# A change to a kernel

A Trainium2 kernel in raw Bass. Each change is traced through the code before it is run; then its result is given, and at the end why.

## The inputs

From the reference program:

~~~python
kernel_name = 'mk_sandwich_d2_jaxref_r8_9b1127'
~~~

The reference program's inputs, by name, type and shape:

~~~text
L0_attn_x: float32 [2, 512, 512]
L0_attn_in_proj_w: float32 [18560, 512]
L0_attn_conv_w: float32 [10240, 1, 4]
L0_attn_conv_b: float32 [10240]
L0_attn_dt_bias: float32 [128]
L0_attn_A_log: float32 [128]
L0_attn_D: float32 [128]
L0_attn_norm_w: float32 [8192]
L0_attn_out_proj_w: float32 [512, 8192]
L0_ffn_gate_q: int32 [1792, 512]
L0_ffn_gate_absmax: float32 [14336]
L0_ffn_up_q: int32 [1792, 512]
L0_ffn_up_absmax: float32 [14336]
L0_ffn_down_q: int32 [512, 1792]
L0_ffn_down_absmax: float32 [14336]
L1_attn_wq: float32 [512, 4096]
L1_attn_wk: float32 [512, 1024]
L1_attn_wv: float32 [512, 1024]
L1_attn_wo: float32 [4096, 512]
L1_ffn_W: float32 [512, 512]
L1_ffn_w_scale: float32 []
L1_ffn_b: float32 [512]
L1_ffn_b_scale: float32 []
~~~

## The kernel

This version passes the check below. Parts that the changes do not touch are left out, as marked.

~~~python
from contextlib import ExitStack
import numpy as np
import concourse.bass as bass
from concourse import mybir
F32 = mybir.dt.float32
I32 = mybir.dt.int32
ACT = mybir.ActivationFunctionType
ALU = mybir.AluOpType
AX = mybir.AxisListType
P = 128
B, S, D = 2, 512, 512
T = B * S
NT = T // P
KD = D // P
BT_ = S // P
EPS = 1e-5
H, HP, NS, G, TAPS = 128, 64, 128, 8, 4
INTER = H * HP
GH = H // G
GC = GH * HP
GT = GC // P
# ... lines 22 to 30 left out
QH, KVH, HD = 32, 8, 128
QG = QH // KVH
# ... lines 33 to 35 left out
class Signal:
    def __init__(self, sem):
        self.sem, self.base = sem, 0
class Kernel:
# ... lines 40 to 45 left out
    def sem(self, name):
        return self.whole.enter_context(self.nc.semaphore(name))
    def keep(self, name, shape, dt=F32):
        return self.whole.enter_context(self.nc.sbuf_tensor(name, shape, dt))
# ... lines 50 to 53 left out
def constants_block(k):
# ... lines 55 to 57 left out
    with nc.Block() as block:
        @block.gpsimd
        def _(pool):
            pool.memset(k.ident[:, :], 0.0).then_inc(ident_zero, 1)
            pool.memset(k.causal[:, :], 1.0).then_inc(mask_one, 1)
            pool.wait_ge(ident_zero, 1)
            pool.affine_select(out=k.ident[:, :], in_=k.ident[:, :], compare_op=ALU.not_equal, fill=1.0,
                               base=0, pattern=[[-1, P]], channel_multiplier=1).then_inc(ident_done, 1)
            pool.wait_ge(mask_one, 1)
            pool.affine_select(out=k.causal[:, :], in_=k.causal[:, :], compare_op=ALU.is_ge, fill=0.0,
                               base=0, pattern=[[1, P]], channel_multiplier=-1).then_inc(mask_done, 1)
def norm_block(k, name, y, x_src, x, out=None, turned=None):
# ... lines 70 to 73 left out
    with ExitStack() as ctx:
        sb = lambda n, shape: ctx.enter_context(nc.sbuf_tensor(f"{name}_{n}", shape, F32))
# ... lines 76 to 89 left out
        def _(sp):
            if from_dram:
                sp.dma_start(res[:, :, :], x_src.rearrange("(t p) d -> p t d", p=P)).then_inc(x_in.sem, 16)
            if out is not None:
                for t in range(NT):
                    sp.wait_ge(x_new.sem, x_new.base + t + 1)
                    sp.dma_start(rows(out, t), x[:, t, :]).then_inc(x_out.sem, 16)
                sp.wait_ge(x_out.sem, x_out.base + 16 * NT)
        @block.vector
        def _(dve):
            dve.memset(eps[:, :], EPS).then_inc(eps_set.sem, 1)
            if y is not None:
                for t in range(NT):
                    dve.bn_stats(st[:, t, :], y[:, t, :]).then_inc(stats.sem, 1)
                for t in range(NT):
                    dve.wait_ge(stats.sem, stats.base + t + 1)
                    dve.bn_aggr(mv[:, t, :], st[:, t, :]).then_inc(mom.sem, 1)
                dve.wait_ge(root.sem, root.base + 1)
                dve.reciprocal(rs[:, :], sd[:, :]).then_inc(inv.sem, 1)
                dve.wait_ge(inv.sem, inv.base + 1)
                for t in range(NT):
                    dve.tensor_scalar(y[:, t, :], y[:, t, :], mv[:, t, 0:1], rs[:, t:t + 1],
                                      ALU.subtract, ALU.mult).then_inc(shift.sem, 1)
            if from_dram:
                dve.wait_ge(x_in.sem, x_in.base + 16)
            for t in range(NT):
                if y is not None:
                    dve.wait_ge(shift.sem, shift.base + t + 1)
                    dve.tensor_tensor(x[:, t, :], res[:, t, :], y[:, t, :], ALU.add).then_inc(x_new.sem, 1)
                    dve.wait_ge(x_new.sem, x_new.base + t + 1)
                if turned is not None:
                    dve.bn_stats(st2[:, t, :], x[:, t, :]).then_inc(stats2.sem, 1)
            if turned is not None:
                for t in range(NT):
                    dve.wait_ge(stats2.sem, stats2.base + t + 1)
                    dve.bn_aggr(mv2[:, t, :], st2[:, t, :]).then_inc(mom2.sem, 1)
                dve.wait_ge(root2.sem, root2.base + 1)
                dve.reciprocal(rs2[:, :], sd2[:, :]).then_inc(inv2.sem, 1)
                dve.wait_ge(inv2.sem, inv2.base + 1)
                for t in range(NT):
                    if t >= 2:
                        dve.wait_ge(turned_s.sem, turned_s.base + t - 1)
                    dve.tensor_scalar(xn[:, t % 2, :], x[:, t, :], mv2[:, t, 0:1], rs2[:, t:t + 1],
                                      ALU.subtract, ALU.mult).then_inc(normed.sem, 1)
        @block.scalar
        def _(act):
            act.wait_ge(eps_set.sem, eps_set.base + 1)
            if y is not None:
                act.wait_ge(mom.sem, mom.base + NT)
                act.activation(sd[:, :], mv[:, :, 1], ACT.Sqrt, bias=eps[:, 0:1]).then_inc(root.sem, 1)
            if turned is not None:
                act.wait_ge(mom2.sem, mom2.base + NT)
                act.activation(sd2[:, :], mv2[:, :, 1], ACT.Sqrt, bias=eps[:, 0:1]).then_inc(root2.sem, 1)
                for t in range(NT):
                    act.wait_ge(turned_s.sem, turned_s.base + t + 1)
                    act.activation(turned[:, :, t * P:(t + 1) * P], pt[t % 2][:, :, :],
                                   ACT.Copy).then_inc(moved.sem, 1)
        @block.tensor
        def _(pe):
            if turned is None:
                return
            for t in range(NT):
                pe.wait_ge(normed.sem, normed.base + t + 1)
                if t >= 2:
                    pe.wait_ge(moved.sem, moved.base + t - 1)
                for c in range(KD):
                    last = pe.transpose(pt[t % 2][:, c, :], xn[:, t % 2, c * P:(c + 1) * P], k.ident[:, :])
# ... lines 157 to 166 left out
    for signal, count in counts.items():
        signal.base += count
def decay_block(k, xT):
# ... lines 170 to 176 left out
    with ExitStack() as ctx:
        sb = lambda n, shape: ctx.enter_context(nc.sbuf_tensor(n, shape, F32))
        w = sb("wdt", [P, KD, H])
        bias = sb("dt_bias", [H, 1])
# ... lines 181 to 197 left out
        def _(sp):
            sp.dma_start(w[:, :, :], dr["w_dt"]).then_inc(w_in, 16)
            sp.dma_start(bias[:, :], dr["dt_bias"]).then_inc(s_in, 16)
# ... lines 201 to 221 left out
        def _(pe):
# ... lines 223 to 229 left out
            for n in range(2 * NT):
# ... lines 231 to 233 left out
                pe.transpose(pt[n % 2][:, 0:H], src[:, (n % NT) * P:(n % NT + 1) * P],
                             k.ident[:, :]).then_inc(turn_s, 1)
            pe.wait_ge(tok_s, 2 * NT - 1)
            pe.transpose(pt[0][0:NT, 0:H], ac[:, P - 1:T:P], k.ident[:, :]).then_inc(last_s, 1)
        @block.scalar
        def _(act):
            act.wait_ge(s_in, 32)
            for b in range(B):
                act.wait_ge(proj, b + 1)
                act.activation(v[:, b * S:(b + 1) * S], pd[:, b, :], ACT.Identity,
                               bias=bias[:, 0:1]).then_inc(v_s, 1)
# ... lines 245 to 247 left out
            act.activation(va[:, :], va[:, :], ACT.Exp, scale=-1.0).then_inc(e_s, 1)
            act.activation(aneg[:, :], alog[:, :], ACT.Exp).then_inc(a_s, 1)
            act.wait_ge(e_s, 1)
            act.wait_ge(one_s, 1)
            act.activation(va[:, :], va[:, :], ACT.Ln, bias=ones[:, 0:1]).then_inc(l_s, 1)
            for n in range(2 * NT):
                act.wait_ge(turn_s, n + 1)
                dst = ac_tok[:, n, :] if n < NT else small[:, 0, n - NT, :]
                act.activation(dst, pt[n % 2][:, 0:H], ACT.Copy).then_inc(tok_s, 1)
            act.wait_ge(last_s, 1)
            act.activation(lastT[:, :], pt[0][0:NT, 0:H], ACT.Copy).then_inc(lastT_s, 1)
            act.wait_ge(tok_s, 2 * NT)
            act.activation(small[:, 1, :, :], ac_tok[:, :, :], ACT.Exp).then_inc(ea_s, 1)
            act.wait_ge(last_in, 16)
            act.activation(small[:, 3, :, :], lastB[:, :, :], ACT.Exp).then_inc(eal_s, 1)
            act.wait_ge(dif_s, 1)
            act.activation(dec_tok, dec_tok, ACT.Exp).then_inc(dec_s, 1)
        @block.vector
        def _(dve):
            dve.memset(ones[:, :], 1.0).then_inc(one_s, 1)
            dve.wait_ge(l_s, 1)
            dve.scalar_tensor_tensor(out=dt[:, :], in0=v[:, :], scalar=0.0, in1=va[:, :],
                                     op0=ALU.max, op1=ALU.add).then_inc(sp_s, 1)
# ... lines 271 to 273 left out
            dve.tensor_scalar(aneg[:, :], aneg[:, :], -1.0, None, ALU.mult).then_inc(na_s, 1)
            dve.wait_ge(dt_s, 1)
            dve.wait_ge(na_s, 1)
            dve.tensor_scalar(ad[:, :], dt[:, :], aneg[:, 0:1], None, ALU.mult).then_inc(ad_s, 1)
            dve.wait_ge(ad_s, 1)
            dve.wait_ge(one_s, 1)
            for c in range(NT):
                cs = slice(c * P, (c + 1) * P)
                dve.tensor_tensor_scan(ac[:, cs], ones[:, :], ad[:, cs], 0.0,
                                       ALU.mult, ALU.add).then_inc(scan_s, 1)
# ... lines 284 to 286 left out
def mamba_block(k, xT, acc):
    nc, dr = k.nc, k.dram
    HALF = GC // 512
# ... lines 290 to 293 left out
    OFFS = NT - B
    assert CT % RING == 0
    w_in = [k.sem(f"w_in{i}") for i in range(RING)]
    (cw_in, wg_in, wo_in, sm_in, wo_scaled, proj, tap, taps, conv, silu, hs_turned, hs_moved) = map(k.sem, (
        "conv_w_in", "w_gate_in", "w_out_in", "decay_small_in", "w_out_scaled", "projected",
        "own_tap", "tap_chain", "convolved", "silu_done", "hs_turned", "hs_moved"))
    (rows_in0, rows_in1, diffed, exped, cb, cbm, mready, gate_mm, gate_silu, off_mm, off_scaled, xch_s, xdec_s, skip_s,
     base_s, st_mm, st_dec, st_new, diag_mm, y_s, g_s, sq_s, g_turned, g_moved, out_mm, out_moved,
     var_s, root_s, inv_s, acc_s, sm_eps, zero_acc) = map(k.sem, (
        "rows_in0", "rows_in1", "decay_diffed", "decay_exped", "cb_done", "cb_masked", "mix_ready", "gate_done",
        "gate_silu", "off_done", "off_scaled", "x_dt", "x_dt_decayed", "skip_done", "base_done", "state_done",
        "state_decayed", "state_new", "diag_done", "y_done", "g_done", "squared", "g_turned", "g_moved",
        "out_done", "out_moved", "var_eps", "group_root", "group_inverse", "acc_added", "m_eps_set", "acc_zeroed"))
    rows_in = [rows_in0, rows_in1]
    with ExitStack() as ctx:
        sb = lambda n, shape: ctx.enter_context(nc.sbuf_tensor(n, shape, F32))
        ring = sb("ring", [P, RING, KD, P])
        cw = sb("cw", [P, CT, TAPS + 1])
        tmp = sb("tmp", [P, TMP, 512])
        hs = sb("hs", [P, NT, GC])
        BTt = sb("BTt", [P, T])
        CTt = sb("CTt", [P, T])
        Btok = sb("Btok", [P, NT, NS])
        wgate = sb("wgate", [P, KD, GC])
        wout = sb("wout", [P, GT, D])
        normw = sb("normw", [P, GT])
        small = sb("msmall", [P, 5, NT, GH])
        skip = sb("skip", [P, GH])
        mix = sb("mix", [P, 2, GH, P])
        cbs = sb("cbs", [P, P])
        sg = sb("sg", [P, GC])
# ... lines 325 to 331 stand in the diff
        ss = sb("ss", [P, NT])
        rr = sb("rr", [P, NT])
        eps = sb("m_eps", [P, 1])
        bank = [ctx.enter_context(nc.psum_tensor(f"mb{i}", [P, 512], F32)) for i in range(8)]
        block = ctx.enter_context(nc.Block())
        per = lambda ap: ap.rearrange("p (h c) -> p h c", c=HP)
        heads = lambda n, c: spread(small[:, n, c, :], HP)
        DT_, EA, DEC, EAL, AC = range(5)
        half = lambda ap, n: ap[:, n * 512:(n + 1) * 512]
        hh = lambda n: slice(n * 512 // HP, (n + 1) * 512 // HP)
        @block.sync
        def _(sp):
            def decay_rows(g, c):
                if c >= 2:
# ... lines 346 to 348 left out
            with sp.Fori(0, G) as g:
                sp.wait_ge(conv, g * STEPS + 1)
                sp.dma_start(cw[:, :, :], dr["conv"][g]).then_inc(cw_in, 16)
                for i in range(CT):
# ... lines 353 to 357 left out
                    if i == RING - 1:
                        sp.wait_ge(gate_mm, g * NT + NT)
                        sp.dma_start(wgate[:, :, :], dr["w_gate"][g]).then_inc(wg_in, 16)
                        sp.wait_ge(out_mm, g * NT + 1)
                        sp.dma_start(wout[:, :, :], dr["w_out"][g]).then_inc(wo_in, 16)
                        sp.dma_start(normw[:, :], dr["norm_w"][g]).then_inc(wo_in, 16)
                        sp.wait_ge(st_new, g * OFFS + 1)
# ... lines 365 to 372 left out
        def _(pe):
            pe.sem_inc(gate_mm, NT)
            pe.sem_inc(st_mm, 1)
            pe.sem_inc(out_mm, 1)
            pe.sem_inc(diag_mm, 1)
            pe.wait_ge(zero_acc, 1)
            with pe.Fori(0, G) as g:
                pe.wait_ge(out_moved, g * NT + 1)
                pe.wait_ge(st_new, g * OFFS + 1)
                for n in range(STEPS + 2):
# ... lines 383 to 390 left out
                                             xT[:, c, b * S:(b + 1) * S], start=(c == 0), stop=(c == KD - 1))
                        last.then_inc(proj, 1)
                    m = n - 2
                    if m >= B:
                        i, b = m // B, m % B
                        pe.wait_ge(silu, g * STEPS + m + 1)
                        if m >= B + 2:
                            pe.wait_ge(hs_moved, g * TURNS + m - B - 1)
                        src = BTt[:, b * S:(b + 1) * S] if i == 1 else tmp[:, m % TMP, :]
                        for c in range(BT_):
                            last = pe.transpose(bank[4 + m % 2][:, c * P:(c + 1) * P],
                                                src[:, c * P:(c + 1) * P], k.ident[:, :])
                        last.then_inc(hs_turned, 1)
                pe.wait_ge(hs_moved, (g + 1) * TURNS)
# ... lines 405 to 416 stand in the diff
                    for t in range(GT):
                        last = pe.matmul(bank[2][:, :], gT[:, t, :], wout[:, t, :], start=(t == 0), stop=(t == GT - 1))
                    last.then_inc(out_mm, 1)
                pe.wait_ge(silu, (g + 1) * STEPS)
                score(0)
                pe.wait_ge(wg_in, 16 * g + 16)
# ... lines 423 to 430 stand in the diff
                                             half(wgate[:, t, :], n), start=(t == 0), stop=(t == KD - 1))
                    last.then_inc(gate_mm, 1)
# ... lines 433 to 439 stand in the diff
                        last.then_inc(off_mm, 1)
                    if not final:
                        pe.wait_ge(xdec_s, g * OFFS + done + 1)
# ... lines 443 to 466 stand in the diff
                for n in range(STEPS + 3):
                    if n < STEPS:
                        i = n // B
                        act.wait_ge(proj, g * STEPS + n + 1)
                        turned = max(0, n - TMP + 1 - B)
                        if turned:
                            act.wait_ge(hs_turned, g * TURNS + turned)
                        act.activation(tmp[:, n % TMP, :], bank[n % 4][:, :], ACT.Identity,
                                       bias=cw[:, i, TAPS:TAPS + 1], scale=cw[:, i, TAPS - 1:TAPS]).then_inc(tap, 1)
                    m = n - 1
                    if 0 <= m < STEPS:
                        i, b = m // B, m % B
                        act.wait_ge(conv, g * STEPS + m + 2)
                        dst = (CTt, BTt)[i][:, b * S:(b + 1) * S] if i < 2 else tmp[:, m % TMP, :]
                        act.activation(dst, tmp[:, m % TMP, :], ACT.Silu).then_inc(silu, 1)
                    m = n - 3
                    if m >= B:
                        i, b = m // B, m % B
                        act.wait_ge(hs_turned, g * TURNS + m - B + 1)
                        dst = (Btok[:, b * BT_:(b + 1) * BT_, :] if i == 1 else
                               hs[:, b * BT_:(b + 1) * BT_, (i - 2) * P:(i - 1) * P])
                        act.activation(dst, bank[4 + m % 2][:, :].rearrange("p (c n) -> p c n", n=P),
                                       ACT.Copy).then_inc(hs_moved, 1)
# ... lines 490 to 495 stand in the diff
                    if c:
                        act.wait_ge(g_s, g * NT + c)
                    for n in range(HALF):
                        last = act.activation(half(sg, n), bank[n][:, :], ACT.Silu)
# ... lines 500 to 518 stand in the diff
            with pool.Fori(0, G) as g:
                pool.wait_ge(wo_in, 32 * g + 32)
                for t in range(GT):
                    pool.tensor_tensor(wout[:, t, :], wout[:, t, :], normw[:, t:t + 1].broadcast_to([P, D]),
                                       ALU.mult).then_inc(wo_scaled, 1)
                pool.wait_ge(sm_in, 32 * g + 32)
                pool.wait_ge(hs_moved, (g + 1) * TURNS)
                for c in range(NT):
                    first, final = c % BT_ == 0, c % BT_ == BT_ - 1
                    done = c - c // BT_
                    pool.wait_ge(diag_mm, g * NT + c + 1)
                    pool.tensor_tensor(per(xch[:, :]), per(hs[:, c, :]), heads(DT_, c), ALU.mult).then_inc(xch_s, 1)
                    if not final:
                        pool.wait_ge(xch_s, g * NT + c + 1)
                        pool.wait_ge(st_mm, g * OFFS + done + 1)
                        pool.tensor_tensor(per(xdec[:, :]), per(xch[:, :]), heads(DEC, c), ALU.mult).then_inc(xdec_s, 1)
                    pool.wait_ge(y_s, g * NT + c + 1)
                    pool.tensor_tensor(per(base[:, :]), per(hs[:, c, :]), spread(skip[:, :], HP),
                                       ALU.mult).then_inc(skip_s, 1)
                    if not first:
                        pool.wait_ge(skip_s, g * NT + c + 1)
                        if not final:
                            pool.wait_ge(off_mm, g * OFFS + done)
# ... lines 542 to 548 stand in the diff
            dve.memset(acc[:, :, :], 0.0).then_inc(zero_acc, 1)
            dve.sem_inc(conv, 1)
            dve.sem_inc(st_new, 1)
            dve.sem_inc(y_s, 1)
            dve.wait_ge(zero_acc, 1)
            dve.sem_inc(acc_s, 1)
            with dve.Fori(0, G) as g:
                dve.wait_ge(cw_in, 16 * g + 16)
                for n in range(STEPS):
                    i = n // B
                    dve.wait_ge(tap, g * STEPS + n + 1)
                    for a in range(1, TAPS):
                        if a > 1:
                            dve.wait_ge(taps, g * ((TAPS - 2) * STEPS) + (TAPS - 2) * n + a - 1)
                        ins = dve.scalar_tensor_tensor(
                            out=tmp[:, n % TMP, a:], in0=bank[n % 4][:, 0:512 - a],
                            scalar=cw[:, i, TAPS - 1 - a:TAPS - a], in1=tmp[:, n % TMP, a:],
                            op0=ALU.mult, op1=ALU.add)
# ... lines 567 to 573 left out
                def masked_mix(c):
                    dve.wait_ge(cb, g * NT + c + 1)
                    if c:
                        dve.wait_ge(mready, g * NT + c)
                    dve.tensor_tensor(cbs[:, :], bank[3][:, 0:P], k.causal[:, :], ALU.mult).then_inc(cbm, 1)
                    dve.wait_ge(cbm, g * NT + c + 1)
                    dve.wait_ge(exped, g * NT + c + 1)
                    dve.tensor_tensor(mix[:, c % 2, :, :], mix[:, c % 2, :, :],
                                      cbs[:, :].unsqueeze(1).broadcast_to([P, GH, P]), ALU.mult).then_inc(mready, 1)
                dve.wait_ge(sm_in, 32 * g + 32)
                diff(0)
                masked_mix(0)
                for c in range(NT):
                    first, final = c % BT_ == 0, c % BT_ == BT_ - 1
# ... lines 588 to 593 stand in the diff
                        for n in range(HALF):
                            last = dve.tensor_tensor(per(half(u, n)), per(bank[2 + n][:, :]),
                                                     spread(small[:, EA, c, hh(n)], HP), ALU.mult)
                        last.then_inc(off_scaled, 1)
                    if not final:
                        dve.wait_ge(st_mm, g * OFFS + done + 1 + 1)
                        if not first:
                            dve.wait_ge(st_dec, g * (OFFS - B) + c - 2 * (c // BT_))
                        for n in range(HALF):
                            if first:
                                last = dve.tensor_copy(half(state, n), bank[4 + n][:, :])
                            else:
                                last = dve.tensor_tensor(half(state, n), half(state, n), bank[4 + n][:, :], ALU.add)
                        last.then_inc(st_new, 1)
                    dve.wait_ge(diag_mm, g * NT + c + 2)
                    dve.wait_ge(skip_s, g * NT + c + 1)
                    if not first:
                        dve.wait_ge(base_s, g * OFFS + done)
                    for n in range(HALF):
                        last = dve.tensor_tensor(half(u, n), bank[6 + n][:, :], half(base, n), ALU.add)
                    last.then_inc(y_s, 1)
                    if c + 1 < NT:
# ... lines 616 to 622 stand in the diff
                dve.wait_ge(out_moved, g * NT + NT + 1)
                for c in range(NT):
                    dve.scalar_tensor_tensor(out=acc[:, c, :], in0=outg[:, c, :], scalar=rr[:, c:c + 1],
                                             in1=acc[:, c, :], op0=ALU.mult, op1=ALU.add).then_inc(acc_s, 1)
def ffn_block(k, xT, y):
    nc, dr = k.nc, k.dram
    W3 = 3 * D
    LOW = range(1, 7)
    HIGH = range(9, 16)
    (q_in0, q_in1, a_in0, a_in1, low_m, low_a, high_m, high_a, decoded, scaled, gu_mm, silu_s, h_s, down_mm, y_s) = map(
        k.sem, ("q_in0", "q_in1", "scale_in0", "scale_in1", "low_masked", "low_added", "high_masked",
                "high_added", "decoded", "w_scaled", "gate_up_done", "ffn_silu", "hidden_done", "down_done", "ffn_y"))
    q_in, a_in = [q_in0, q_in1], [a_in0, a_in1]
    with ExitStack() as ctx:
        sb = lambda n, shape, dt=F32: ctx.enter_context(nc.sbuf_tensor(n, shape, dt))
# ... lines 638 to 647 left out
        bank = [ctx.enter_context(nc.psum_tensor(f"fb{i}", [P, 512], F32)) for i in range(8)]
# ... lines 649 to 660 left out
        def _(dve):
            dve.sem_inc(scaled, 4)
            dve.sem_inc(decoded, 1)
            dve.sem_inc(h_s, 4)
            def decode(n, j, e):
# ... lines 666 to 668 left out
                dve.tensor_scalar(low[:, :], q[:, e, :], 0.0, NF4[0], ALU.is_equal, ALU.mult).then_inc(low_a, 1)
                dve.wait_ge(decoded, n + 1)
                dve.tensor_scalar(high[:, :], q[:, e, :], 8.0, NF4[8], ALU.is_equal, ALU.mult).then_inc(high_m, 1)
                for i in range(nh):
                    dve.wait_ge(high_a, n * nh + i + 1)
                    dve.tensor_scalar(hm[:, i % 2, :], q[:, e, :], float(HIGH[i]), NF4[HIGH[i]],
                                      ALU.is_equal, ALU.mult).then_inc(high_m, 1)
                    if i < nl:
                        dve.tensor_scalar(lm[:, i % 2, :], q[:, e, :], float(LOW[i]), NF4[LOW[i]],
                                          ALU.is_equal, ALU.mult).then_inc(low_m, 1)
                        dve.wait_ge(low_m, n * nl + i + 1)
                        dve.wait_ge(low_a, n * (nl + 1) + i + 1)
                        dve.tensor_tensor(low[:, :], low[:, :], lm[:, i % 2, :], ALU.add).then_inc(low_a, 1)
                dve.wait_ge(high_a, n * nh + nh + 2)
                dve.wait_ge(low_a, (n + 1) * (nl + 1))
                dve.tensor_tensor(low[:, :], low[:, :], high[:, :], ALU.add).then_inc(decoded, 1)
# ... lines 685 to 687 left out
                dve.tensor_tensor(wgu[:, e, :], low[:, 0:2 * D], am[:, e, 0:2 * D], ALU.mult).then_inc(scaled, 1)
                dve.tensor_tensor(wd[:, bass.ds(n, 1), :].rearrange("p a d -> p (a d)"), low[:, 2 * D:],
                                  am[:, e, 2 * D:], ALU.mult).then_inc(scaled, 1)
            def hidden(n, e):
                for b in range(B):
                    dve.wait_ge(silu_s, 2 * n + b + 1)
                    dve.tensor_tensor(hT[:, bass.ds(n, 1), b * S:(b + 1) * S].rearrange("p a d -> p (a d)"),
                                      bank[4 * e + 2 + b][:, :], sgm[:, b * S:(b + 1) * S],
                                      ALU.mult).then_inc(h_s, 1)
# ... lines 697 to 709 left out
        def _(pool):
            pool.sem_inc(high_a, 2)
            with pool.Fori(0, MT // 2) as j:
                for e in range(2):
                    n = 2 * j + e
                    nh = len(HIGH)
                    for i in range(nh):
                        pool.wait_ge(high_m, n * (nh + 1) + i + 2)
                        pool.wait_ge(high_a, n * nh + i + 2)
                        pool.tensor_tensor(high[:, :], high[:, :], hm[:, i % 2, :], ALU.add).then_inc(high_a, 1)
        @block.tensor
        def _(pe):
            pe.sem_inc(gu_mm, 4)
# ... lines 723 to 741 left out
        def _(act):
# ... lines 743 to 749 left out
            for t in range(0, NT, 2):
                act.wait_ge(down_mm, t + 1)
                act.activation(y[:, t, :], bank[t][:, :], ACT.Copy).then_inc(y_s, 1)
def attention_block(k, xT, acc):
    nc, dr = k.nc, k.dram
    SCALE = float(HD) ** -0.5
    R = (1 + QG) * B
    (table_in, w_in, wo_in, proj, v_mm, v_moved, cosd, sind, roped, acc_zero, sc_mm, masked, maxed, nb_s, exp_s,
     rec_s, norm_s, p_turned, p_moved, pv_mm, o_moved, out_mm, acc_s) = map(k.sem, (
         "rope_in", "qkv_in", "wo_head_in", "qk_projected", "v_done", "v_moved", "cos_done", "sin_done", "roped",
         "attn_acc_zero", "score_done", "score_masked", "score_max", "max_scaled", "score_exp", "sum_inverse",
         "prob_normed", "prob_turned", "prob_moved", "pv_done", "o_moved", "wo_done", "attn_added"))
    with ExitStack() as ctx:
        sb = lambda n, shape: ctx.enter_context(nc.sbuf_tensor(n, shape, F32))
        cos = sb("cos", [P, S])
        sin = sb("sin", [P, S])
        window = sb("window", [P, 2 * P])
        wqkv = sb("wqkv", [P, QG + 2, KD, HD])
        wo = sb("wo", [P, QG, D])
        qk = sb("qk", [P, 1 + QG, T])
# ... lines 770 to 776 stand in the diff
        rc = sb("rc", [P, 2, QG])
        pT = sb("pT", [P, 2, QG, P])
        oT = sb("oT", [P, QG, P])
        duo = [ctx.enter_context(nc.psum_tensor(f"duo{i}", [P, QG, 2 * P], F32)) for i in range(3)]
        pvb = ctx.enter_context(nc.psum_tensor("pvb", [P, 512], F32))
        wob = ctx.enter_context(nc.psum_tensor("wob", [P, 512], F32))
        block = ctx.enter_context(nc.Block())
        def bank(i):
            return duo[i // 2][:, :, :].rearrange("p a b -> p (a b)")[:, i % 2 * 512:(i % 2 + 1) * 512]
        def keys(t):
            return slice(P if t % BT_ == 0 else 0, 2 * P)
        @block.sync
        def _(sp):
            sp.dma_start(cos[:, :], dr["cos"]).then_inc(table_in, 16)
            sp.dma_start(sin[:, :], dr["sin"]).then_inc(table_in, 16)
            sp.dma_start(window[:, :], dr["window"]).then_inc(table_in, 16)
            with sp.Fori(0, KVH) as j:
                sp.wait_ge(v_mm, 2 * j + 1)
                sp.dma_start(wqkv[:, :, :, :], dr["w_qkv"][j]).then_inc(w_in, 16)
                sp.wait_ge(out_mm, NT * j + 1)
                sp.dma_start(wo[:, :, :], dr["w_o"][j]).then_inc(wo_in, 16)
        @block.tensor
        def _(pe):
            pe.sem_inc(v_mm, 1)
            pe.sem_inc(out_mm, 1)
            with pe.Fori(0, KVH) as j:
                pe.wait_ge(w_in, 16 * j + 16)
                pe.wait_ge(acc_s, NT * j + 1)
                for r in range(R):
                    h, b = r // B, r % B
                    if r >= 4:
                        pe.wait_ge(sind, 2 * (R * j + r - 3))
                    for c in range(KD):
                        last = pe.matmul(bank(r % 4), wqkv[:, h, c, :], xT[:, c, b * S:(b + 1) * S],
                                         start=(c == 0), stop=(c == KD - 1))
                    last.then_inc(proj, 1)
                for t in range(NT):
                    for c in range(KD):
                        last = pe.matmul(bank(4 + t // 4)[:, t % 4 * P:(t % 4 + 1) * P], xT[:, c, t * P:(t + 1) * P],
                                         wqkv[:, QG + 1, c, :], start=(c == 0), stop=(c == KD - 1))
                    if t % 4 == 3:
# ... lines 818 to 824 stand in the diff
                            pe.wait_ge(masked, NT * j + t - 1)
                        for h in range(QG):
# ... lines 827 to 859 stand in the diff
            dve.wait_ge(acc_zero, 1)
            dve.sem_inc(acc_s, 1)
            dve.wait_ge(table_in, 48)
            with dve.Fori(0, KVH) as j:
                for r in range(R):
                    h, b = r // B, r % B
                    src, HF = bank(r % 4), HD // 2
                    dve.wait_ge(proj, R * j + r + 1)
                    dve.tensor_tensor(ra[:, r % 2, :], src, cos[:, :], ALU.mult).then_inc(cosd, 1)
                    dve.tensor_tensor(rb[0:HF, r % 2, :], src[HF:HD], sin[HF:HD, :], ALU.mult).then_inc(sind, 1)
                    dve.tensor_tensor(rb[HF:HD, r % 2, :], src[0:HF], sin[0:HF, :], ALU.mult).then_inc(sind, 1)
                    dve.wait_ge(cosd, R * j + r + 1)
# ... lines 872 to 900 stand in the diff
                for n in range(2):
# ... lines 902 to 926 stand in the diff
        "tern_w_in", "tern_b_in", "tern_s_in", "w_max", "b_max", "t_ones_set", "max_turned", "max_over_rows",
        "max_spread", "deltas", "below_done", "above_done", "ternary_done", "bias_done", "tern_mm", "tern_y"))
    with ExitStack() as ctx:
        sb = lambda n, shape: ctx.enter_context(nc.sbuf_tensor(n, shape, F32))
        w = sb("tw", [P, KD, D])
        wn = sb("twn", [P, KD, D])
        bias = sb("tb", [P, D])
        bn = sb("tbn", [P, D])
        scl = sb("tscl", [P, 2])
        mx = sb("tmx", [P, 2])
        row = sb("trow", [1, 1])
        ones = sb("tones", [1, P])
        dl = sb("tdl", [P, 2, 2])
        bank = [ctx.enter_context(nc.psum_tensor(f"tb{i}", [P, 512], F32)) for i in range(4)]
        block = ctx.enter_context(nc.Block())
        @block.sync
        def _(sp):
            sp.dma_start(w[:, :, :], dr["tern_w"]).then_inc(w_in, 16)
            sp.dma_start(bias[:, :], dr["tern_b"].unsqueeze(0).broadcast_to([P, D])).then_inc(b_in, 16)
# ... lines 946 to 948 left out
        def _(dve):
            dve.memset(ones[:, :], 1.0).then_inc(one_s, 1)
            dve.wait_ge(b_in, 16)
            dve.tensor_reduce(mx[:, 1:2], bias[:, :], AX.X, ALU.max, apply_absolute_value=True).then_inc(bmax, 1)
            dve.wait_ge(w_in, 16)
            dve.tensor_reduce(mx[:, 0:1], w[:, :, :].rearrange("p c d -> p (c d)"), AX.X, ALU.max,
                              apply_absolute_value=True).then_inc(wmax, 1)
            dve.wait_ge(turned, 1)
            dve.tensor_reduce(row[:, :], bank[0][0:1, 0:P], AX.X, ALU.max).then_inc(gmax, 1)
            dve.wait_ge(bc_mm, 1)
            dve.wait_ge(bmax, 1)
            for n in range(2):
                for m, sign in enumerate((0.05, -0.05)):
                    src = bank[1][:, 0:1] if n == 0 else mx[:, 1:2]
                    dve.tensor_scalar(dl[:, n, m:m + 1], src, sign, None, ALU.mult).then_inc(delta, 1)
            dve.wait_ge(delta, 4)
            dve.wait_ge(s_in, 32)
            for n, (src, neg, done) in enumerate(((w[:, :, :].rearrange("p c d -> p (c d)"),
                                                   wn[:, :, :].rearrange("p c d -> p (c d)"), ternary),
                                                  (bias[:, :], bn[:, :], bias_s))):
                dve.tensor_scalar(neg, src, dl[:, n, 1:2], scl[:, n:n + 1], ALU.is_lt, ALU.mult).then_inc(below, 1)
                dve.wait_ge(below, n + 1)
                dve.tensor_scalar(src, src, dl[:, n, 0:1], scl[:, n:n + 1], ALU.is_gt, ALU.mult).then_inc(above, 1)
                dve.wait_ge(above, n + 1)
                dve.tensor_tensor(src, src, neg, ALU.subtract).then_inc(done, 1)
            dve.wait_ge(bias_s, 1)
            for t in range(NT):
                dve.wait_ge(mm, t + 1)
                dve.tensor_tensor(y[:, t, :], bank[t % 4][:, :], bias[:, :], ALU.add).then_inc(y_s, 1)
        @block.tensor
        def _(pe):
            pe.wait_ge(wmax, 1)
            pe.transpose(bank[0][0:1, 0:P], mx[:, 0:1], k.ident[:, :]).then_inc(turned, 1)
# ... lines 982 to 992 left out
def build(nc, dram, upto=6):
    k = Kernel(nc, dram)
    with k.whole:
        k.ident = k.keep("ident", [P, P])
# ... lines 997 to 1026 left out
def kernel(**inputs):
# ... lines 1028 to 1033 left out
    tiles = lambda v: [np.stack([v[c0 - INTER + g * NS:c0 - INTER + (g + 1) * NS],
                                 v[b0 - INTER + g * NS:b0 - INTER + (g + 1) * NS]]
                                + [v[g * GC + t * P:g * GC + (t + 1) * P] for t in range(GT)]) for g in range(G)]
    conv = np.concatenate([a["L0_attn_conv_w"][:, 0, :], a["L0_attn_conv_b"][:, None]], axis=1)
    arrays = {
        "x": a["L0_attn_x"].reshape(T, D),
        "w_in": np.stack([np.stack([turned(t) for t in g]) for g in tiles(w_in[hs0:])]),
        "w_gate": np.stack([turned(w_in[g * GC:(g + 1) * GC]) for g in range(G)]),
# ... lines 1042 to 1055 left out
    wq = a["L1_attn_wq"].reshape(KD, P, KVH, QG, HD).transpose(2, 1, 3, 0, 4)
# ... lines 1057 to 1059 left out
    arrays["w_o"] = a["L1_attn_wo"].reshape(KVH, QG, HD, D).transpose(0, 2, 1, 3)
# ... lines 1061 to 1082 left out
~~~

## The check

Each version is built for the chip and then run in the instruction-level simulator with its race detector on. The run must end, and the outputs must be finite and agree with the reference within bounds. A version can fail by a data race, a semaphore race, a deadlock, NaN or inf, wrong values, a read of memory that it has not written, or a refusal by the build. The simulator fills memory that was never written with NaN and refuses most reads of bytes that still belong to an earlier tile.

## Change 1, to the kernel above

~~~diff
--- before.py
+++ after.py
@@ -325,7 +325,7 @@
         xch = sb("xch", [P, GC])
         xdec = sb("xdec", [P, GC])
         state = sb("state", [P, GC])
-        u = sb("u", [P, GC])
+        u2 = sb("u", [P, 2, GC])
         base = sb("base", [P, GC])
         gT = sb("gT", [P, GT, P])
         outg = sb("outg", [P, NT, D])
@@ -405,12 +405,13 @@
                 def score(c):
                     cs = slice(c * P, (c + 1) * P)
                     pe.matmul(bank[3][:, 0:P], BTt[:, cs], CTt[:, cs], start=True, stop=True).then_inc(cb, 1)
-                def project(c):
+                def turn(c):
                     pe.wait_ge(g_s, g * NT + c + 1)
                     for t in range(GT):
                         last = pe.transpose(bank[t // 4][:, (t % 4) * P:(t % 4 + 1) * P],
-                                            u[:, t * P:(t + 1) * P], k.ident[:, :])
+                                            u2[:, c % 2, t * P:(t + 1) * P], k.ident[:, :])
                     last.then_inc(g_turned, 1)
+                def project(c):
                     pe.wait_ge(g_moved, g * NT + c + 1)
                     if c == 0:
                         pe.wait_ge(wo_scaled, (g + 1) * GT)
@@ -423,8 +424,10 @@
                 for c in range(NT):
                     first, final = c % BT_ == 0, c % BT_ == BT_ - 1
                     done = c - c // BT_
-                    if c:
-                        pe.wait_ge(g_moved, g * NT + c)
+                    if c > 1:
+                        pe.wait_ge(g_moved, g * NT + c - 1)
+                    elif c:
+                        pe.wait_ge(gate_silu, g * NT + 1)
                     for n in range(HALF):
                         for t in range(KD):
                             last = pe.matmul(bank[n][:, :], xT[:, t, c * P:(c + 1) * P],
@@ -433,7 +436,8 @@
                     if not first:
                         pe.wait_ge(st_new, g * OFFS + done - 0 + 1)
                         pe.wait_ge(cbm, g * NT + c + 1)
-                        pe.wait_ge(out_moved, g * NT + c + 1)
+                        if c > 1:
+                            pe.wait_ge(out_moved, g * NT + c)
                         for n in range(HALF):
                             last = pe.matmul(bank[2 + n][:, :], CTt[:, c * P:(c + 1) * P], half(state, n),
                                              start=True, stop=True)
@@ -443,24 +447,30 @@
                         for n in range(HALF):
                             last = pe.matmul(bank[4 + n][:, :], Btok[:, c, :], half(xdec, n), start=True, stop=True)
                         last.then_inc(st_mm, 1)
+                    if c:
+                        pe.wait_ge(gate_silu, g * NT + c + 1)
+                        turn(c - 1)
                     pe.wait_ge(mready, g * NT + c + 1)
                     pe.wait_ge(xch_s, g * NT + c + 1)
                     for h in range(GH):
                         last = pe.matmul(bank[6 + h * HP // 512][:, h * HP % 512:h * HP % 512 + HP],
                                          mix[:, c % 2, h, :], xch[:, h * HP:(h + 1) * HP], start=True, stop=True)
                     last.then_inc(diag_mm, 1)
+                    if not first:
+                        pe.wait_ge(off_scaled, g * OFFS + done)
+                    else:
+                        pe.wait_ge(cbm, g * NT + c + 1)
                     if c + 1 < NT:
-                        if not first:
-                            pe.wait_ge(off_scaled, g * OFFS + c - c // BT_)
-                        else:
-                            pe.wait_ge(cbm, g * NT + c + 1)
                         score(c + 1)
-                    pe.wait_ge(gate_silu, g * NT + c + 1)
-                    project(c)
+                    if c:
+                        project(c - 1)
+                turn(NT - 1)
+                pe.wait_ge(out_moved, g * NT + NT)
+                project(NT - 1)
         @block.scalar
         def _(act):
             act.sem_inc(out_moved, 1)
-            act.sem_inc(sq_s, 1)
+            act.sem_inc(sq_s, 2)
             act.wait_ge(sm_eps, 1)
             with act.Fori(0, G) as g:
                 act.wait_ge(cw_in, 16 * g + 16)
@@ -490,6 +500,20 @@
                 def exp_rows(c):
                     act.wait_ge(diffed, g * NT + c + 1)
                     act.activation(mix[:, c % 2, :, :], mix[:, c % 2, :, :], ACT.Exp).then_inc(exped, 1)
+                def leave(c):
+                    act.wait_ge(g_turned, g * NT + c + 1)
+                    if c:
+                        act.wait_ge(out_mm, g * NT + c + 1)
+                    for n in range(2):
+                        last = act.activation(gT[:, n * 4:n * 4 + 4, :],
+                                              bank[n][:, :].rearrange("p (t n) -> p t n", n=P), ACT.Copy)
+                    last.then_inc(g_moved, 1)
+                    act.activation(u2[:, c % 2, :], u2[:, c % 2, :], ACT.Square,
+                                   accum_out=ss[:, c:c + 1]).then_inc(sq_s, 1)
+                    act.wait_ge(out_mm, g * NT + c + 2)
+                    if c == 0:
+                        act.wait_ge(acc_s, g * NT + 1)
+                    act.activation(outg[:, c, :], bank[2][:, :], ACT.Copy).then_inc(out_moved, 1)
                 exp_rows(0)
                 for c in range(NT):
                     act.wait_ge(gate_mm, g * NT + c + 1 + NT)
@@ -500,19 +524,10 @@
                     last.then_inc(gate_silu, 1)
                     if c + 1 < NT:
                         exp_rows(c + 1)
-                    act.wait_ge(g_turned, g * NT + c + 1)
                     if c:
-                        act.wait_ge(out_mm, g * NT + c + 1)
-                    for n in range(2):
-                        last = act.activation(gT[:, n * 4:n * 4 + 4, :],
-                                              bank[n][:, :].rearrange("p (t n) -> p t n", n=P), ACT.Copy)
-                    last.then_inc(g_moved, 1)
-                    act.activation(u[:, :], u[:, :], ACT.Square, accum_out=ss[:, c:c + 1]).then_inc(sq_s, 1)
-                    act.wait_ge(out_mm, g * NT + c + 2)
-                    if c == 0:
-                        act.wait_ge(acc_s, g * NT + 1)
-                    act.activation(outg[:, c, :], bank[2][:, :], ACT.Copy).then_inc(out_moved, 1)
-                act.wait_ge(sq_s, g * NT + NT + 1)
+                        leave(c - 1)
+                leave(NT - 1)
+                act.wait_ge(sq_s, g * NT + NT + 2)
                 act.activation(rr[:, :], ss[:, :], ACT.Sqrt, scale=1.0 / GC, bias=eps[:, 0:1]).then_inc(root_s, 1)
         @block.gpsimd
         def _(pool):
@@ -542,7 +557,7 @@
                             pool.tensor_tensor(per(state[:, :]), per(state[:, :]), heads(EAL, c),
                                                ALU.mult).then_inc(st_dec, 1)
                         pool.wait_ge(off_scaled, g * OFFS + done)
-                        pool.tensor_tensor(base[:, :], base[:, :], u[:, :], ALU.add).then_inc(base_s, 1)
+                        pool.tensor_tensor(base[:, :], base[:, :], u2[:, c % 2, :], ALU.add).then_inc(base_s, 1)
         @block.vector
         def _(dve):
             dve.memset(eps[:, :], EPS).then_inc(sm_eps, 1)
@@ -588,6 +603,7 @@
                     done = c - c // BT_
                     if c + 1 < NT:
                         diff(c + 1)
+                    u = u2[:, c % 2, :]
                     dve.wait_ge(sq_s, g * NT + c + 1)
                     if not first:
                         dve.wait_ge(off_mm, g * OFFS + done)
@@ -616,7 +632,7 @@
                         masked_mix(c + 1)
                     dve.wait_ge(y_s, g * NT + c + 2)
                     dve.wait_ge(gate_silu, g * NT + c + 1)
-                    dve.tensor_tensor(u[:, :], u[:, :], sg[:, :], ALU.mult).then_inc(g_s, 1)
+                    dve.tensor_tensor(u, u, sg[:, :], ALU.mult).then_inc(g_s, 1)
                 dve.wait_ge(root_s, g + 1)
                 dve.reciprocal(rr[:, :], rr[:, :]).then_inc(inv_s, 1)
                 dve.wait_ge(inv_s, g + 1)
@@ -770,7 +786,7 @@
         v = sb("v", [P, NT, HD])
         ra = sb("ra", [P, 2, S])
         rb = sb("rb", [P, 2, S])
-        sc = sb("sc", [P, 2, QG, 2 * P])
+        sc = sb("sc", [P, 3, QG, 2 * P])
         mx = sb("mx", [P, 2, QG])
         nb = sb("nb", [P, 2, QG])
         sm = sb("sm", [P, 2, QG])
@@ -818,7 +834,7 @@
                         last.then_inc(v_mm, 1)
                 pe.wait_ge(roped, R * j + R)
                 pe.wait_ge(v_moved, 2 * j + 2)
-                for t in range(NT + 1):
+                for t in range(NT + 3):
                     if t < NT:
                         k0 = 1 if t % BT_ == 0 else 0
                         if t >= 2:
@@ -827,33 +843,37 @@
                             last = pe.matmul(duo[t % 2][:, h, keys(t)], qk[:, 1 + h, t * P:(t + 1) * P],
                                              qk[:, 0, (t - 1 + k0) * P:(t + 1) * P], start=True, stop=True)
                         last.then_inc(sc_mm, 1)
+                    u = t - 3
+                    if u >= 0:
+                        pe.wait_ge(o_moved, NT * j + u + 1)
+                        if u == 0:
+                            pe.wait_ge(wo_in, 16 * j + 16)
+                        else:
+                            pe.wait_ge(acc_s, NT * j + u + 1)
+                        for h in range(QG):
+                            last = pe.matmul(wob[:, :], oT[:, h, :], wo[:, h, :], start=(h == 0), stop=(h == QG - 1))
+                        last.then_inc(out_mm, 1)
+                    u = t - 2
+                    if 0 <= u < NT:
+                        k0 = 1 if u % BT_ == 0 else 0
+                        pe.wait_ge(p_moved, NT * j + u + 1)
+                        if u:
+                            pe.wait_ge(o_moved, NT * j + u)
+                        for kt in range(k0, 2):
+                            last = pe.matmul(pvb[:, :], v[:, u - 1 + kt, :], pT[:, kt, :, :].rearrange("p h q -> p (h q)"),
+                                             start=(kt == k0), stop=(kt == 1))
+                        last.then_inc(pv_mm, 1)
                     u = t - 1
-                    if u < 0:
-                        continue
-                    k0 = 1 if u % BT_ == 0 else 0
-                    pe.wait_ge(norm_s, NT * j + u + 1)
-                    if u:
-                        pe.wait_ge(p_moved, NT * j + u)
-                    for kt in range(k0, 2):
-                        for h in range(QG):
-                            last = pe.transpose(bank(4 + kt)[:, h * P:(h + 1) * P],
-                                                sc[:, u % 2, h, kt * P:(kt + 1) * P], k.ident[:, :])
-                    last.then_inc(p_turned, 1)
-                    pe.wait_ge(p_moved, NT * j + u + 1)
-                    if u:
-                        pe.wait_ge(o_moved, NT * j + u)
-                    for kt in range(k0, 2):
-                        last = pe.matmul(pvb[:, :], v[:, u - 1 + kt, :], pT[:, kt, :, :].rearrange("p h q -> p (h q)"),
-                                         start=(kt == k0), stop=(kt == 1))
-                    last.then_inc(pv_mm, 1)
-                    pe.wait_ge(o_moved, NT * j + u + 1)
-                    if u == 0:
-                        pe.wait_ge(wo_in, 16 * j + 16)
-                    else:
-                        pe.wait_ge(acc_s, NT * j + u + 1)
-                    for h in range(QG):
-                        last = pe.matmul(wob[:, :], oT[:, h, :], wo[:, h, :], start=(h == 0), stop=(h == QG - 1))
-                    last.then_inc(out_mm, 1)
+                    if 0 <= u < NT:
+                        k0 = 1 if u % BT_ == 0 else 0
+                        pe.wait_ge(norm_s, NT * j + u + 1)
+                        if u:
+                            pe.wait_ge(p_moved, NT * j + u)
+                        for kt in range(k0, 2):
+                            for h in range(QG):
+                                last = pe.transpose(bank(4 + kt)[:, h * P:(h + 1) * P],
+                                                    sc[:, u % 3, h, kt * P:(kt + 1) * P], k.ident[:, :])
+                        last.then_inc(p_turned, 1)
         @block.vector
         def _(dve):
             dve.memset(acc[:, :, :], 0.0).then_inc(acc_zero, 1)
@@ -872,29 +892,31 @@
                     dve.wait_ge(sind, 2 * (R * j + r + 1))
                     dve.tensor_tensor(qk[:, h, b * S:(b + 1) * S], ra[:, r % 2, :], rb[:, r % 2, :],
                                       ALU.add).then_inc(roped, 1)
-                for t in range(NT + 1):
+                for t in range(NT + 3):
                     if t < NT:
-                        s, w = t % 2, keys(t)
+                        s, w = t % 3, keys(t)
                         dve.wait_ge(sc_mm, NT * j + t + 1)
-                        if t >= 2:
-                            dve.wait_ge(p_turned, NT * j + t - 1)
-                        dve.tensor_tensor(sc[:, s, :, w], duo[s][:, :, w],
+                        if t >= 3:
+                            dve.wait_ge(p_turned, NT * j + t - 2)
+                        dve.tensor_tensor(sc[:, s, :, w], duo[t % 2][:, :, w],
                                           window[:, w].unsqueeze(1).broadcast_to([P, QG, w.stop - w.start]),
                                           ALU.add).then_inc(masked, 1)
+                        s2 = t % 2
                         dve.wait_ge(masked, NT * j + t + 1)
-                        dve.tensor_reduce(mx[:, s, :], sc[:, s, :, w], AX.X, ALU.max).then_inc(maxed, 1)
+                        dve.tensor_reduce(mx[:, s2, :], sc[:, s, :, w], AX.X, ALU.max).then_inc(maxed, 1)
                         dve.wait_ge(maxed, NT * j + t + 1)
-                        dve.tensor_scalar(nb[:, s, :], mx[:, s, :], -SCALE, None, ALU.mult).then_inc(nb_s, 1)
-                        dve.wait_ge(exp_s, NT * j + t + 1)
-                        dve.reciprocal(rc[:, s, :], sm[:, s, :]).then_inc(rec_s, 1)
-                        dve.wait_ge(rec_s, NT * j + t + 1)
-                        for h in range(QG):
-                            last = dve.tensor_scalar(sc[:, s, h, w], sc[:, s, h, w], rc[:, s, h:h + 1], None, ALU.mult)
-                        last.then_inc(norm_s, 1)
-                    u = t - 1
+                        dve.tensor_scalar(nb[:, s2, :], mx[:, s2, :], -SCALE, None, ALU.mult).then_inc(nb_s, 1)
+                    u = t - 3
                     if u >= 0:
                         dve.wait_ge(out_mm, NT * j + u + 2)
                         dve.tensor_tensor(acc[:, u, :], acc[:, u, :], wob[:, :], ALU.add).then_inc(acc_s, 1)
+                    if t < NT:
+                        dve.wait_ge(exp_s, NT * j + t + 1)
+                        dve.reciprocal(rc[:, s2, :], sm[:, s2, :]).then_inc(rec_s, 1)
+                        dve.wait_ge(rec_s, NT * j + t + 1)
+                        for h in range(QG):
+                            last = dve.tensor_scalar(sc[:, s, h, w], sc[:, s, h, w], rc[:, s2, h:h + 1], None, ALU.mult)
+                        last.then_inc(norm_s, 1)
         @block.scalar
         def _(act):
             with act.Fori(0, KVH) as j:
@@ -902,25 +924,27 @@
                     act.wait_ge(v_mm, 2 * j + n + 2)
                     act.activation(v[:, n * 4:n * 4 + 4, :], bank(4 + n).rearrange("p (t d) -> p t d", d=HD),
                                    ACT.Copy).then_inc(v_moved, 1)
-                for t in range(NT + 1):
+                for t in range(NT + 2):
                     if t < NT:
-                        s, w = t % 2, keys(t)
+                        s, w = t % 3, keys(t)
                         act.wait_ge(nb_s, NT * j + t + 1)
                         for h in range(QG):
-                            last = act.activation(sc[:, s, h, w], sc[:, s, h, w], ACT.Exp, bias=nb[:, s, h:h + 1],
-                                                  scale=SCALE, accum_out=sm[:, s, h:h + 1])
+                            last = act.activation(sc[:, s, h, w], sc[:, s, h, w], ACT.Exp, bias=nb[:, t % 2, h:h + 1],
+                                                  scale=SCALE, accum_out=sm[:, t % 2, h:h + 1])
                         last.then_inc(exp_s, 1)
+                    u = t - 2
+                    if u >= 0:
+                        act.wait_ge(pv_mm, NT * j + u + 1)
+                        act.wait_ge(out_mm, NT * j + u + 1)
+                        act.activation(oT[:, :, :].rearrange("p h q -> p (h q)"), pvb[:, :], ACT.Copy).then_inc(o_moved, 1)
                     u = t - 1
-                    if u >= 0:
+                    if 0 <= u < NT:
                         act.wait_ge(p_turned, NT * j + u + 1)
                         if u:
                             act.wait_ge(pv_mm, NT * j + u)
                         for kt in range(1 if u % BT_ == 0 else 0, 2):
                             last = act.activation(pT[:, kt, :, :].rearrange("p h q -> p (h q)"), bank(4 + kt), ACT.Copy)
                         last.then_inc(p_moved, 1)
-                        act.wait_ge(pv_mm, NT * j + u + 1)
-                        act.wait_ge(out_mm, NT * j + u + 1)
-                        act.activation(oT[:, :, :].rearrange("p h q -> p (h q)"), pvb[:, :], ACT.Copy).then_inc(o_moved, 1)
 def ternary_block(k, xT, y):
     nc, dr = k.nc, k.dram
     (w_in, b_in, s_in, wmax, bmax, one_s, turned, gmax, bc_mm, delta, below, above, ternary, bias_s, mm, y_s) = map(k.sem, (
~~~

### Trace

1. Hunks in order.
 - Mamba SBUF: `u` [P,GC] becomes `u2` [P,2,GC].
 - PE: `project` is split into `turn` (banks 0,1) and `project` (bank 2), both run one chunk late. The waits on `g_moved`, `gate_silu`, `out_moved` and `off_scaled` move.
 - ACT: `sq_s` starts at 2, and `leave(c-1)` runs in trip c.
 - Pool and DVE: they use `u2[:, c % 2, :]`.
 - Attention: `sc` gets 3 slots. PE runs scores(t), wo(t-3), pv(t-2), turn(t-1). DVE moves acc to t-3, ahead of the reciprocal. ACT moves the oT copy to t-2.

2. Banks 0 and 1 in mamba. PE trip c does gate(c), later turn(c-1).
 - c=0: the group-start wait `out_moved, g*NT+1` covers every earlier `outg` copy, which ACT issued after its gT copies.
 - c=1: gate(1) overwrites gate(0), and `gate_silu, g*NT+1` covers the Silu read.
 - c=5: gate(5) overwrites turn(3), and `g_moved, g*NT+4` is leave(3).
 - turn(c-1) overwrites gate(c), after `gate_silu, g*NT+c+1`.
 - turn(7) overwrites turn(6), and project(6) just before waited for `g_moved` 7. These banks are ordered.

3. Bank 2: can off(c) or project(c-1) overwrite unread data?
 - off(5) follows project(3). `out_moved, g*NT+5` counts the seed 1 plus outg(0..3), which is right.
 - off(1) has no such wait, but no project has run in this group, and earlier copies are covered by the group-start wait.
 - project(c-1) after off(c) has `off_scaled, g*OFFS+done`.
 - Trip 4 is `first`: project(3) follows project(2), whose reader is outg(2). No direct `out_moved` stands there. turn(3) waits `gate_silu` 5, and project(3) waits `g_moved` 4. ACT issues both of those after outg(2). The Trainium skill calls the ScalarE queue strict FIFO, and a wait on a later ACT instruction's completion is what is used here.
 - project(7) has `out_moved, g*NT+NT`, which is outg(6).

4. Bank 3: score(c+1) comes after `off_scaled` for non-first trips and after `cbm, c+1` for first ones. off(c) waits `cbm, g*NT+c+1`. Both readers are covered.

5. `u2` reuse. DVE trip c writes slot c%2 after `sq_s, g*NT+c+1`.
 - With seed 2 this means squares 0..c-2 of the group. Square(c-2) follows `g_turned` c-1, so PE's read is over too.
 - g=1, c=0 needs 9 = 2+7, which is square(6), slot 0. c=1 needs square(7).
 - Pool's read of the slot precedes `base_s`, on which DVE's y write waits.
 - `act.wait_ge(sq_s, g * NT + NT + 2)` is all the squares. The first read of either slot follows a full y write over both halves.

6. gT and outg. leave(c) writes gT after `out_mm, g*NT+c+1`, which with seed 1 is project(c-1). For c=0 the previous group's outg(7) needed project(7). outg(0) keeps its `acc_s` wait. Closed.

7. Does the mamba rotation deadlock? Trip c of ACT is silu(c), exp(c+1), leave(c-1).
 - silu(c) needs gate(c) and g_s(c-1). exp(c+1) needs DVE diff(c+1), which opens DVE trip c.
 - leave(c-1) needs turn(c-1), which needs silu(c) and g_s(c-1). It then needs project(c-1).
 - project(c-1) needs off_scaled(c), diag(c) and g_moved(c-1). off_scaled(c) needs square(c-2), which belongs to ACT trip c-1. diag(c) needs mready(c), made in DVE trip c-1 from exp(c), ahead of leave(c-2).
 - masked_mix(c+1) needs score(c+1), issued before project(c-1), and exp(c+1), issued before leave(c-1).
 - Tail: turn(7), outg(6), project(7), leave(7), root_s. No edge points back.

8. Attention start-up.
 - t=0: sc0, mask0, exp0, norm0.
 - t=1: PE sc1, turn0. ACT exp1, p0.
 - t=2: PE sc2, pv0, turn1. ACT exp2, o0, p1.
 - t=3: PE sc3, wo0 (o0), pv1 (p1, o0), turn2 (norm2, p1). DVE mask3, nb3, acc0, then exp3.
 - wo0 depends on ACT trip 2, which does not need acc0. wo1 at t=4 waits `acc_s` NT*j+2, acc0, from DVE trip 3. No cycle.
 - Tail: PE t=8 has wo5, pv6, turn7; t=9 has wo6, pv7; t=10 has wo7. ACT ends at t=9 with o7, DVE at t=10 with acc7. The guards skip u=8.

9. Attention reuse.
 - mask(t) writes `sc` slot t%3 after `p_turned, NT*j+t-2`, which is turn(t-3). Next j starts after acc7, past all turns.
 - nb, mx and sm have two slots. nb(t) follows DVE's wait for exp(t-2), and exp(t) follows nb(t), which follows the completed reciprocal(t-2).
 - pT: `pv_mm, NT*j+u`. pvb: `o_moved` u. oT: `out_mm, NT*j+u+1` is wo(u-1). wob: `acc_s, NT*j+u+1` is acc(u-1). Banks 4,5: `p_moved` u.
 - duo[t%2] is rewritten after mask(t-2). `s`, `w` and `s2` survive until the norm lines of the same trip.

10. Operands: `u2[:, c % 2, :]` is a 2-D slice of SBUF, and `half(u, n)` slices it again. DVE assigns `u` before its uses in the trip. These are legal.

11. Space. `u2` adds 4096 bytes per partition. Printed mamba tensors:
 - hs 32768, BTt+CTt+Btok 12288, wgate+wout 32768, mix 16384, sg 4096, xch+xdec+state+base 16384, u2 8192, gT 4096, outg 16384 and about 3.5 KB of small ones, about 146.8 KB.
 - `ring` and `tmp` add 2048*(RING+TMP), and their constants are left out. The kept tensors are largely left out too; ident, causal and perhaps three 16 KiB arrays would give 50176.
 - That gives roughly 197000 + 2048*(RING+TMP) against about 212,800, so it could sit near the limit. The total cannot be formed, so no refusal can be claimed. Attention grows 4096 on a far smaller sum.

12. Weighing: every moved access found an ordering line. The riskiest is DVE's write of `u2` against PE's late turn, closed by `dve.wait_ge(sq_s, g * NT + c + 1)` with seed 2. The next is project(3) over outg(2), closed by ACT order through `g_moved`. What remains is the unseen space total. The forecast is a pass, with a build refusal for space as the main alternative.

Verdict before the run: it passes the check (chance of passing: 77 in 100).

### Result

The version passed the check.

## Why change 1 passed

A near version failed with a data race:

~~~text
PsumBankConflict: PSUM bank conflict (core 0): PE WRITE(mb0) and the earlier Activation READ(mb0) both use PSUM bank 0, partitions 0-31, and nothing orders them: the earlier instruction is Activation instruction #95 and engine PE is only synchronized with Activation instructions through #94.
Prior Instruction I-1630 : ACT Activation wait:S[gate_done]>=R[Activation_tmp_1627] out=[dt.float32@sg_set:[[1024, 128], [1, 512]]] in=[dt.float32@mb0_set:[[512, 128], [1, 512]], 0, 1, 0] func=ActivationFunctionType.Silu 
[cut]
~~~

From that version to this one:

~~~diff
--- before.py
+++ after.py
@@ -427,4 +427,6 @@
                     if c > 1:
                         pe.wait_ge(g_moved, g * NT + c - 1)
+                    elif c:
+                        pe.wait_ge(gate_silu, g * NT + 1)
                     for n in range(HALF):
                         for t in range(KD):
~~~

The most fragile place is PE trip c = 1. `project` now runs a chunk late, so gate(1) overwrites `bank[0]` and `bank[1]` while these still hold gate(0), which ACT reads with `ACT.Silu` into `sg`. The general wait, `g_moved` at `g * NT + c - 1`, starts only at c = 2.

At c = 1 the line that holds is `pe.wait_ge(gate_silu, g * NT + 1)`. The near version lacks it. Its message names exactly this pair: a PE write of mb0 against an Activation read of mb0 with `func=ActivationFunctionType.Silu`, instruction #95, with PE synchronized only through #94. In trip 0 PE had waited for `mready`, which goes back only to `exp_rows(0)`, issued just before that Silu; #94 is therefore likely that Exp.

In the kernel before the change, `pe.wait_ge(gate_silu, g * NT + c + 1)` stood before `project(c)` in trip 0, and `g_moved` at `g * NT + c` covered c = 1.

The deciding rule is in the message and in the Trainium skill's PSUM page: accesses by two engines to one bank and quadrant must be ordered. The page says the chip does not arbitrate such a collision but raises an error. From c = 2 on, `g_moved` covers leave(c-2), the last reader.

The trace in hindsight. The forecast was right. Step 2 decided it: it singles out c = 1 and closes it with `gate_silu, g*NT+1`, the very line the near version lacks. Recounted, `out_moved` at c = 5 is seed 1 plus four copies; `sq_s` at g = 1, c = 0 is 9 = 2 + 7; the attention tail ends with wo7 at t = 10. One sentence of step 5 is false: the first read of `u2` slot 1 is Pool's `base` add in trip 1, and it comes before that trip's y write. What it follows is DVE's full write of both halves from `bank[2 + n]`, through `off_scaled`, so the read still finds written bytes. The other steps hold. Step 11 rested on a guess at the kept tensors and on `RING` and `TMP`, which are left out; the pass settles that the build found space. It also settles the cycle doubts of steps 7 and 8 in the simulator.

To carry over. When a pipeline stage is moved one trip later, list the waits it used to carry, and check the first trips separately wherever the replacement wait is guarded by a condition such as `c > 1`: the bank's last reader there may be a different instruction.
